# A change to a kernel

A Trainium2 kernel in raw Bass. Each change is traced through the code before it is run; then its result is given, and at the end why.

## The inputs

From the reference program:

~~~python
kernel_name = 'mk_audio_tower_d2_tok_audfeat1024_r4_049f2f'
~~~

The reference program's inputs, by name, type and shape:

~~~text
x: float32 [8, 750, 256]
L0_attn_Wq: float32 [16, 256]
L0_attn_bq: float32 [16]
L0_attn_Wk: float32 [16, 256]
L0_attn_bk: float32 [16]
L0_attn_Wv: float32 [16, 256]
L0_attn_bv: float32 [16]
L0_ffn_w_gate: float32 [704, 256]
L0_ffn_w_up: float32 [704, 256]
L0_ffn_w_down: float32 [256, 704]
L1_attn_attn_circuit_params: float32 [16, 16]
L1_attn_ffn_circuit_params: float32 [16]
L1_attn_w1: float32 [1024, 16]
L1_attn_b1: float32 [1024]
L1_attn_w2: float32 [256, 1024]
L1_attn_b2: float32 [256]
L1_attn_gamma1: float32 [256]
L1_attn_beta1: float32 [256]
L1_attn_gamma2: float32 [256]
L1_attn_beta2: float32 [256]
L1_ffn_Wg: float32 [8, 256]
L1_ffn_routing_bias: float32 [8]
L1_ffn_W1: float32 [8, 682, 256]
L1_ffn_W2: float32 [8, 682, 256]
L1_ffn_W3: float32 [8, 256, 682]
L1_ffn_Ws1: float32 [682, 256]
L1_ffn_Ws2: float32 [682, 256]
L1_ffn_Ws3: float32 [256, 682]
~~~

## The kernel

This version passes the check below. Parts that the changes do not touch are left out, as marked.

~~~python
from contextlib import ExitStack
import concourse.bass as bass
from concourse import mybir
F32 = mybir.dt.float32
F32R = mybir.dt.float32r
I32 = mybir.dt.int32
ALU = mybir.AluOpType
ACT = mybir.ActivationFunctionType
AX = mybir.AxisListType
P = 128
D = 256
KD = D // P
TILES = 24
CT = 4
CHUNKS = TILES // CT
CW = CT * P
TOK = TILES * P
HD = 16
KS = 66
FI = 704
FK = 6
BLK = 16
NF = 1024
FT = NF // P
NJ = TILES // 2
MAXG = 8
QC = 2 * 32 + HD
EXPERTS = 8
TOPK = 4
HID = 682
HK = 6
FULL = (HK - 1) * P
HT = HID - FULL
LOW = P // 2
W12_COLS = 2 * FULL + P + 8
GATE_PARTS = (slice(0, TILES - CT), slice(TILES - CT, TILES))
NORMS = ("x", "y1", "z1", "z2", "y2")
ACT_NORMS = ("y1", "z2")
EPS = 1e-5
W12 = KD * W12_COLS
W3 = HK * D
SLOT = 2 * (W12 + W3)
SCRATCH = 2752
ARENA = TILES * D + 2 * KD * TOK + 2 * SLOT + 2 * HK * CW + W12 + W3 + SCRATCH
ROUND = 1.5 * 2.0 ** 23
TWO_PI_HI = 6.28125
TWO_PI_LO = 0.0019353071795864769
INV_TWO_PI = 0.15915494309189535
HALF_PI = 1.5707963267948966
class Order:
    def __init__(self, eng, sem):
        self.eng, self.sem, self.total, self.base, self.k = eng, sem, 0, 0, 0
    def enter(self, i, per):
        self.base, self.per, self.k = self.total + i * per, per, 0
    def leave(self, rounds):
        assert self.k == self.per, (self.k, self.per)
        self.total += rounds * self.per
        self.base, self.k = self.total, 0
    def step(self, ins, alone=None):
        self.k += 1
        ins.then_inc(self.sem, 1)
        self.eng.wait_ge(self.sem, self.base + self.k)
        if alone is not None:
            self.eng.sem_inc(alone, 1)
    def settle(self):
        self.total += self.k
        self.base, self.k = self.total, 0
def tower(nc, x_rows, x_cols, wqkv, bqkv, w_gu, w_dn, cos_w1, cos_w2, vecs, wg, rbias,
          ident_in, before_in, e_w12, e_w3, out):
    ctx = ExitStack()
    with ctx:
        def sem(name):
            return ctx.enter_context(nc.semaphore(name))
        def sb(name, shape, dt=F32):
            return ctx.enter_context(nc.sbuf_tensor(name, shape, dt))
        ident = sb("ident", [P, P])
        wqkv_sb = sb("wqkv_sb", [P, KD, 3 * HD])
        bqkv_sb = sb("bqkv_sb", [P, 3 * HD])
        vec_sb = sb("vec_sb", [P, 5, D])
        wg_sb = sb("wg_sb", [P, KD, EXPERTS])
        rb_sb = sb("rb_sb", [P, EXPERTS])
        before = sb("before", [P, EXPERTS, EXPERTS])
        neg_half = sb("neg_half", [P, CT])
        norms = {}
        for kind in NORMS:
            norms[kind] = dict(stats=sb(f"stats_{kind}", [P, CT, 6]), mv=sb(f"mv_{kind}", [P, CT, 2]),
                               var_eps=sb(f"var_eps_{kind}", [P, CT]), rstd=sb(f"rstd_{kind}", [P, CT]))
        neg_mean = {kind: sb(f"neg_mean_{kind}", [P, CT]) for kind in ACT_NORMS}
        shift = {kind: sb(f"shift_{kind}", [P, CT]) for kind in ACT_NORMS}
        gates = sb("gates", [P, TILES, EXPERTS])
        weights = sb("weights", [P, TILES, EXPERTS])
        row_top = sb("row_top", [P, TILES])
        half_pi = sb("half_pi", [P, 1])
        to_round = sb("to_round", [P, 2])
        base = -(-nc.sbuf_base // 32) * 32
        sb("arena", [P, ARENA])
        def at(name, word, shape, dt=F32):
            return nc.alloc_sbuf_tensor_at(name, shape, dt, offset=base + 4 * word)
        H0 = 0
        U0 = H0 + TILES * D
        C0 = U0 + 2 * KD * TOK
        R0 = C0 + 2 * SLOT + 2 * HK * CW
        S0 = R0 + W12 + W3
        END = S0 + SCRATCH
        assert END == ARENA
        h = at("h", H0, [P, TILES, D])
        u_hi = at("u_hi", U0, [P, KD, TOK], F32R)
        u_lo = at("u_lo", U0 + KD * TOK, [P, KD, TOK], F32R)
        kT = at("kT", U0, [P, TOK], F32R)
        qT = at("qT", U0 + TOK, [P, TOK], F32R)
        o = C0
        def nxt(name, shape, dt=F32):
            nonlocal o
            n = 1
            for s in shape[1:]:
                n *= s
            t = at(name, o, shape, dt)
            o += -(-n // 8) * 8
            return t
        xT = [nxt(f"xT{i}", [P, KD, CW]) for i in range(2)]
        p_seg = nxt("p_seg", [P, CT, P])
        pT_seg = nxt("pT_seg", [P, CT, P])
        ln1 = nxt("ln1", [P, CT, D])
        ln1T = nxt("ln1T", [P, KD, CW])
        qkv = nxt("qkv", [P, CT, 3 * HD])
        kq_pack = nxt("kq_pack", [P, 2, CT, 3 * HD])
        seg_max = nxt("seg_max", [P, CT])
        seg_sum = nxt("seg_sum", [P, CT])
        seg_rec = nxt("seg_rec", [P, CT])
        v1 = nxt("v1", [P, TILES, HD + 1])
        q_st = nxt("q_st", [P, CW], F32R)
        row_max = nxt("row_max", [P, CT, CHUNKS])
        neg_max = nxt("neg_max", [P, CT])
        neg_max2 = nxt("neg_max2", [P, CT, 2])
        probs = nxt("probs", [P, 2, 2, CW])
        oT = nxt("oT", [P, CW])
        att_rec = nxt("att_rec", [P, CT])
        wq_e = nxt("wq_e", [P, FI])
        wq_t = nxt("wq_t", [P, FI])
        wq_s = nxt("wq_s", [P, 3, 64])
        assert o <= C0 + 2 * SLOT
        raw_ffn = at("raw_ffn", R0, [P, 11 * D + 2 * FI])
        raw_w12 = at("raw_w12", R0, [P, KD, W12_COLS])
        raw_w3 = at("raw_w3", R0 + W12, [P, HK, D])
        o = C0
        wgu = nxt("wgu", [P, KD, 2 * FI])
        wdn = nxt("wdn", [P, FK, D])
        w1p = nxt("w1p", [P, NF], F32R)
        xqT = nxt("xqT", [P, KD, CW])
        hqT = nxt("hqT", [P, FK, P])
        qcT = nxt("qcT", [P, CW], F32R)
        xa = nxt("xa", [P, CT, D])
        assert o <= C0 + SLOT
        o = C0 + 2 * SLOT
        w2s = nxt("w2s", [P, FT, D])
        rT = nxt("rT", [P, FT, 2 * P])
        f_t = [nxt(f"f_t{i}", [P, FI]) for i in range(2)]
        q_s = nxt("q_s", [P, 3, 64])
        qc_pack = nxt("qc_pack", [P, CT, QC])
        ones = nxt("ones", [P, P])
        assert o <= R0, (o, R0)
        o = R0
        t_a = nxt("t_a", [P, CT, D])
        t_b = nxt("t_b", [P, CT, D])
        t_c = nxt("t_c", [P, CT, D])
        x1 = nxt("x1", [P, CT, D])
        assert o <= S0
        o = S0
        xe = nxt("xe", [P, CT, D])
        xc = nxt("xc", [P, CT, D])
        g_t = nxt("g_t", [P, FI])
        assert o <= END
        raw_w1 = at("raw_w1", S0, [P, NF])
        o = C0
        slot = []
        for i in range(2):
            slot.append(dict(
                w12=[nxt(f"w12_{x}{i}", [P, KD, W12_COLS], F32R) for x in ("hi", "lo")],
                w3=nxt(f"w3_{i}", [P, HK, 2, D], F32R)))
        hid = [nxt(f"hid_{x}", [P, HK, CW], F32R) for x in ("hi", "lo")]
        assert o == R0
        raw_shared = (at("raw_shared12", C0 + SLOT + W12, [P, KD, W12_COLS]),
                      at("raw_shared3", C0 + SLOT + 2 * W12, [P, HK, 2, D]))
        o = S0
        act_t = nxt("act_t", [P, 2, CW])
        prod_t = nxt("prod_t", [P, 2, CW])
        gate_rel = nxt("gate_rel", [P, TILES, EXPERTS])
        gate_exp = nxt("gate_exp", [P, TILES, EXPERTS])
        assert o <= END
        o = C0
        beats = nxt("beats", [P, TILES, EXPERTS, EXPERTS])
        ties = nxt("ties", [P, TILES, EXPERTS, EXPERTS])
        assert o <= C0 + KD * 2 * FI + FK * D
        ps = ctx.enter_context(nc.psum_tensor("ps", [P, 8, 512], F32))
        psf = ps[:, :, :].rearrange("p b n -> p (b n)")
        names = """consts_loaded xT0_loaded xT1_loaded rows0_loaded rows1_loaded ffn_loaded w12c_loaded
        raw_loaded stored dve_order act_order stage_done waited neg_half_ready packs_zeroed
        scores_ready negmax_ready probs_ready probsT_ps probsT_ready attn_ready var_ready
        rstd_ready ln_ready lnT_ps lnT_ready qkv_ready packs_ready packsT_ps packsT_ready
        qst_ready max_scores max_free negmax2_ready negT_ps qmax_ready
        st_ready p_ready p_used oT_ready o_ps o_used
        w1p_zeroed wT_ps wT_free w1p_hi w1p_ready xq_ready xqT_ps xqT_ready gu_ready silu_ready gu_used
        hq_ready hqT_ps hqT_ready dn_ready pool_order tc_free turns_ready y1_normed red_ready cos_ready
        qc_ready qcT_ps qcT_ready rel_ps rel_ready w2_ready
        u_ready uT_ps uT_f32 uT_hi gate_ps gate_used gate_rel_ready gate_exp_ready weights_ready
        shared_loaded shared_hi shared_ready w_hi w_split h12_ready silu_done pair_free hid_hi hid_ready acc_ready acc_used""".split()
        names += [f"{what}_{kind}" for kind in NORMS for what in ("var", "rstd")]
        s = {n: sem(n) for n in names}
        block = ctx.enter_context(nc.Block())
        def stage_end(eng, n):
            eng.drain().then_inc(s["stage_done"], 1)
            eng.wait_ge(s["stage_done"], 5 * n)
        def wait_alone(eng, sem, value):
            eng.wait_ge(sem, value)
            eng.sem_inc(s["waited"], 1)
        def mm3(outp, st_hi, st_lo, mv_hi, mv_lo, start, stop):
            nc.tensor.matmul(outp, st_hi, mv_hi, start=start, stop=False)
            nc.tensor.matmul(outp, st_hi, mv_lo, start=False, stop=False)
            return nc.tensor.matmul(outp, st_lo, mv_hi, start=False, stop=stop)
        def segments(eng, scores, step):
            scores(0, 0)
            step(0, 0, True, False, True)
            with eng.Fori(0, CHUNKS // 2 - 1) as k:
                step(2 * k + 1, 1, True, True, True)
                step(2 * k + 2, 0, True, True, True)
            step(CHUNKS - 1, 1, True, True, False)
            step(CHUNKS, 0, False, True, False)
        def attention(eng, step):
            step(0, False, True, True)
            with eng.Fori(1, CHUNKS - 2) as c:
                step(c, True, True, True)
            step(CHUNKS - 2, True, True, False)
            step(CHUNKS - 1, True, False, False)
        def pipeline(eng, step):
            step(0, True, False, False)
            step(1, True, True, False)
            with eng.Fori(2, CHUNKS - 1) as i:
                step(i, True, True, True)
            step(CHUNKS - 1, True, True, True)
            step(CHUNKS, False, True, True)
            step(CHUNKS + 1, False, False, True)
        def x_follows(i, X):
            return X and not (isinstance(i, int) and i == CHUNKS - 1)
        def parts(u, half, c):
            flat3 = lambda t: t[:, :, :].rearrange("p k n -> p (k n)")
            n = W12 // CHUNKS
            w3 = slot[u]["w3"][:, bass.ds(c, 1), half, :].rearrange("p k d -> p (k d)")
            return ((flat3(slot[u]["w12"][half])[:, bass.ds(c * n, n)], flat3(raw_w12)[:, bass.ds(c * n, n)]),
                    (w3, raw_w3[:, bass.ds(c, 1), :].rearrange("p k d -> p (k d)")))
        def each_expert(eng, body):
            body(0, 1, True)
            with eng.Fori(0, EXPERTS // 2 - 1) as i:
                body(2 * i + 1, 0, True)
                body(2 * i + 2, 1, True)
            body(EXPERTS - 1, 0, True)
            body(EXPERTS, 1, False)
        def shared(half):
            return slot[1]["w12"][half][:, :, :], slot[1]["w3"][:, :, half, :]
        def shared_raw():
            return raw_shared[0][:, :, :], raw_shared[1][:, :, 1, :]
        def WT(g):
            if g < 6:
                k, j0 = g // 3, 4 * (g % 3)
                w = min(4, 11 - j0) * P
                return wgu[:, k, j0 * P:j0 * P + w], ps[:, g % 4, 0:w]
            k = 2 * (g - 6)
            return wdn[:, k:k + 2, :], ps[:, g % 4, :].rearrange("p (a n) -> p a n", a=2)
        @block.sync
        def _(sp):
            for dst, src in ((ident, ident_in), (wqkv_sb, wqkv), (bqkv_sb, bqkv), (vec_sb, vecs),
                             (wg_sb, wg), (rb_sb, rbias), (before, before_in)):
                full = tuple(slice(None) for _ in dst.shape)
                sp.dma_start(dst[full], src).then_inc(s["consts_loaded"], 16)
            def load_chunk(c, u):
                sp.dma_start(xT[u][:, :, :], x_cols[bass.ds(c, 1)].rearrange("a p k t -> p (a k) t")).then_inc(s[f"xT{u}_loaded"], 16)
                sp.dma_start(h[:, bass.ds(c * CT, CT), :],
                             x_rows[bass.ds(c, 1)].rearrange("a p t d -> p (a t) d")).then_inc(s[f"rows{u}_loaded"], 16)
# ... lines 278 to 294 left out
            def load_expert(e):
                sp.dma_start(raw_w12[:, :, :], e_w12[bass.ds(e, 1)].rearrange("a p k n -> p (a k) n")).then_inc(s["raw_loaded"], 16)
                sp.dma_start(raw_w3[:, :, :], e_w3[bass.ds(e, 1)].rearrange("a p k n -> p (a k) n")).then_inc(s["raw_loaded"], 16)
# ... lines 298 to 316 left out
            def shifts_before(i, kind):
                if kind == "y1":
                    return 0 if isinstance(i, int) and i == 1 else 2 * i - 3
                return 2 * CHUNKS - 1 if isinstance(i, int) and i == CHUNKS + 1 else 2 * i - 2
            def step(i, X, Y, Z):
                for kind, there, c in (("y1", Y, i - 1), ("z1", Z, i - 2), ("z2", Z, i - 2), ("y2", Y, i - 1),
                                       ("x", x_follows(i, X), i + 1)):
                    if not there:
                        continue
                    nm = norms[kind]
                    pool.wait_ge(s["var_" + kind], c + 1)
                    ins = nc.gpsimd.tensor_tensor(nm["rstd"][:, :], nm["var_eps"][:, :], neg_half[:, :], ALU.pow)
                    if kind in ACT_NORMS:
                        ins.then_inc(s["pool_order"], 1)
                        pool.wait_ge(s["pool_order"], shifts_before(i, kind) + 1)
                        ins = nc.gpsimd.tensor_tensor(shift[kind][:, :], neg_mean[kind][:, :], nm["rstd"][:, :], ALU.mult)
                    ins.then_inc(s["rstd_" + kind], 1)
# ... lines 334 to 338 left out
        def _(act):
            A = nc.scalar.activation
            act.sem_inc(s["packsT_ready"], 1)
            act.wait_ge(s["packs_zeroed"], 1)
            def segment_scores(i, u):
                act.wait_ge(s["negmax_ready"], i + 1)
                for t in range(CT):
                    ins = A(p_seg[:, t, :], ps[:, 0, t * P:(t + 1) * P], ACT.Exp, bias=seg_max[:, t:t + 1],
                            scale=1.0 / 16, accum_out=seg_sum[:, t:t + 1])
                ins.then_inc(s["probs_ready"], 1)
# ... lines 349 to 364 left out
            def place_queries(c):
                A(q_st[0:48, :], qT[0:48, bass.ds(c * CW, CW)].bitcast(F32), ACT.Copy).then_inc(s["qst_ready"], 1)
            def copy_maxima(c):
                act.wait_ge(s["negT_ps"], c + 1)
                A(qT[64:66, bass.ds(c * CW, CW)], ps[0:2, 5, :], ACT.Copy).then_inc(s["qmax_ready"], 1)
# ... lines 370 to 400 left out
            def ffn_steps(c):
                def silu(t):
                    act.wait_ge(s["gu_ready"], CT * c + t + 1)
                    A(g_t[:, :], psf[:, 1024:1024 + FI], ACT.Silu).then_inc(s["silu_ready"], 1)
                def hidden(t):
                    act.wait_ge(s["hqT_ps"], CT * c + t + 1)
                    A(hqT[:, :, :], psf[:, 0:FK * P].rearrange("p (k n) -> p k n", k=FK), ACT.Copy).then_inc(s["hqT_ready"], 1)
                return silu, hidden
            def circuit_steps(c):
                def cosine(j):
                    d = t_c[:, :, :] if j == 0 else t_c[:, :, 0:HD]
                    act.wait_ge(s["red_ready"], 2 * c + j + 1)
                    A(d, d, ACT.Abs).then_inc(s["act_order"], 1)
                    act.wait_ge(s["act_order"], 2 * c + j + 1)
                    A(d, d, ACT.Sin, bias=half_pi[:, :], scale=-1.0).then_inc(s["cos_ready"], 1)
                def relu(j):
                    act.wait_ge(s["rel_ps"], FT * c + j + 1)
                    f = 2 * (j % 4)
                    A(rT[:, f:f + 2, :].rearrange("p f n -> p (f n)"), ps[:, 5 + j % 2, :], ACT.Relu).then_inc(s["rel_ready"], 1)
                return cosine, relu
            def gate_exponentials(n):
                tiles = GATE_PARTS[n]
                act.wait_ge(s["gate_rel_ready"], n + 1)
                A(gate_exp[:, tiles, :], gate_rel[:, tiles, :], ACT.Exp).then_inc(s["gate_exp_ready"], 1)
            def normalise(kind, dst, c):
                act.wait_ge(s["rstd_" + kind], c + 1)
                for t in range(CT):
                    ins = A(dst[:, t, :], h[:, bass.ds(c * CT + t, 1), :].rearrange("p a d -> p (a d)"), ACT.Identity,
                            bias=shift[kind][:, t:t + 1], scale=norms[kind]["rstd"][:, t:t + 1])
                return ins
            def step(i, X, Y, Z):
                silu, hidden = ffn_steps(i)
                cosine, relu = circuit_steps(i - 1)
                y, z = i - 1, i - 2
                if not Y and not X:
                    gate_exponentials(0)
                if X:
                    act.wait_ge(s["xqT_ps"], i + 1)
                    A(xqT[:, :, :], ps[:, 0:2, :], ACT.Copy).then_inc(s["xqT_ready"], 1)
                if Y:
                    normalise("y1", t_a, y).then_inc(s["y1_normed"], 1)
                    if Z:
                        act.wait_ge(s["tc_free"], z + 1)
                    act.wait_ge(s["y1_normed"], y + 1)
                    A(t_c[:, :, :], t_a[:, :, :], ACT.Identity, bias=to_round[:, 0:1], scale=INV_TWO_PI).then_inc(s["turns_ready"], 1)
                    act.wait_ge(s["turns_ready"], 2 * y + 1)
                    A(t_c[:, :, :], t_c[:, :, :], ACT.Identity, bias=to_round[:, 1:2]).then_inc(s["turns_ready"], 1)
                if X:
                    silu(0)
                if Z:
                    normalise("z2", x1, z).then_inc(s["u_ready"], 1)
                if Y:
                    cosine(0)
                if Z:
                    act.wait_ge(s["uT_ps"], z + 1)
                    A(xa[:, :, :].rearrange("p a b -> p (a b)"), psf[:, 5 * 512:7 * 512], ACT.Copy).then_inc(s["uT_f32"], 1)
                    A(u_hi[:, :, bass.ds(z * CW, CW)], ps[:, 5:7, :], ACT.Copy).then_inc(s["uT_hi"], 1)
                if X:
                    silu(1)
                    hidden(0)
                if Y:
                    cosine(1)
                if Y:
                    act.wait_ge(s["qcT_ps"], i)
                    A(qcT[0:QC, :], ps[0:QC, 5, :], ACT.Copy).then_inc(s["qcT_ready"], 1)
                if X:
                    silu(2)
                if Y:
                    relu(0)
                    relu(1)
                    relu(2)
                    relu(3)
                if X:
                    hidden(1)
                    silu(3)
                    hidden(2)
                if Y:
                    relu(4)
                    relu(5)
                if X:
                    hidden(3)
                if Y:
                    relu(6)
                    relu(7)
# ... lines 485 to 488 left out
            def split_hi(x, u, c):
                for dst, src in parts(u, 0, c):
                    ins = A(dst, src, ACT.Copy)
                ins.then_inc(s["w_hi"], 1)
# ... lines 493 to 508 left out
        def _(dve):
            V = nc.vector
# ... lines 511 to 522 left out
            def norm_stats(kind, src, var_sem):
                nm = norms[kind]
                for t in range(CT):
                    ins = V.bn_stats(nm["stats"][:, t, :], src(t))
                od.step(ins, s["waited"])
                for t in range(CT):
                    ins = V.bn_aggr(nm["mv"][:, t, :], nm["stats"][:, t, :])
                od.step(ins)
                if kind in ACT_NORMS:
                    V.tensor_scalar(neg_mean[kind][:, :], nm["mv"][:, :, 0], -1.0, None, ALU.mult)
                V.tensor_scalar(nm["var_eps"][:, :], nm["mv"][:, :, 1], EPS, None, ALU.add).then_inc(s[var_sem], 1)
            def normalise(kind, dst, src, rstd_sem, n):
                nm = norms[kind]
                dve.wait_ge(s[rstd_sem], n)
                for t in range(CT):
                    ins = V.tensor_scalar(dst(t), src(t), nm["mv"][:, t, 0:1], nm["rstd"][:, t:t + 1], ALU.subtract, ALU.mult)
                return ins
            def segment_scores(i, u):
                dve.wait_ge(s["scores_ready"], i + 1)
                od.step(V.reduce_max(seg_rec[:, :], ps[:, 0, :].rearrange("p (a b) -> p a b", a=CT), AX.X))
                V.tensor_scalar(seg_max[:, :], seg_rec[:, :], -1.0 / 16, None, ALU.mult).then_inc(s["negmax_ready"], 1)
            def segment_step(i, u, att, proj, ahead):
                if proj:
                    c = i - 1
                    hp = h[:, bass.ds(c * CT, CT), :]
                    norm_stats("x", lambda t: hp[:, t, :], "var_ready")
                    normalise("x", lambda t: ln1[:, t, :], lambda t: hp[:, t, :], "rstd_ready", c + 1).then_inc(s["ln_ready"], 1)
                if att:
                    dve.wait_ge(s["attn_ready"], i + 1)
                    od.step(V.reciprocal(seg_rec[:, :], seg_sum[:, :]))
                    for t in range(CT):
                        hv = h[:, bass.ds(i * CT + t, 1), :].rearrange("p a d -> p (a d)")
                        ins = V.tensor_scalar(hv, psf[:, 1024 + t * D:1024 + (t + 1) * D], seg_rec[:, t:t + 1], None, ALU.mult)
                    od.step(ins, s["waited"])
                if ahead:
                    segment_scores(i + 1, 1 - u)
                if proj:
                    dve.wait_ge(s["qkv_ready"], c + 1)
                    od.step(V.tensor_tensor(qkv[:, :, :], ps[:, 6, 0:CT * 48].rearrange("p (t n) -> p t n", t=CT),
                                            bqkv_sb[:, :].unsqueeze(1).to_broadcast([P, CT, 48]), ALU.add))
                    q, k = qkv[:, :, 0:HD], qkv[:, :, HD:2 * HD]
                    qp, kp = kq_pack[:, 0], kq_pack[:, 1]
                    V.tensor_copy(qp[:, :, 0:HD].bitcast(F32R), q)
                    V.tensor_copy(kp[:, :, 0:HD].bitcast(F32R), k)
                    V.tensor_copy(qp[:, :, HD:2 * HD].bitcast(F32R), q)
                    V.tensor_copy(v1[:, bass.ds(c * CT, CT), 0:HD], qkv[:, :, 2 * HD:3 * HD])
                    od.step(V.tensor_copy(kp[:, :, 2 * HD:3 * HD].bitcast(F32R), k))
                    V.tensor_tensor(qp[:, :, 2 * HD:3 * HD], q, qp[:, :, 0:HD], ALU.subtract)
                    V.tensor_tensor(kp[:, :, HD:2 * HD], k, kp[:, :, 0:HD], ALU.subtract).then_inc(s["packs_ready"], 1)
            segment_scores(0, 0)
            segment_step(0, 0, True, False, True)
            od.settle()
            with dve.Fori(0, CHUNKS // 2 - 1) as k:
                od.enter(k, 2 * 7)
                segment_step(2 * k + 1, 1, True, True, True)
                segment_step(2 * k + 2, 0, True, True, True)
            od.leave(CHUNKS // 2 - 1)
            segment_step(CHUNKS - 1, 1, True, True, False)
            segment_step(CHUNKS, 0, False, True, False)
            od.settle()
            stage_end(dve, 1)
            def quantise(dst, src, e, cc, sc, nb, eng_od):
                v = lambda t: t.rearrange("p (b k) -> p b k", k=BLK)
                am, scl, rec = sc[:, 0, 0:nb], sc[:, 1, 0:nb], sc[:, 2, 0:nb]
                wide = lambda t: t.unsqueeze(2).to_broadcast([P, nb, BLK])
                eng_od.step(V.tensor_reduce(am, v(src), AX.X, ALU.max, apply_absolute_value=True))
                V.tensor_scalar(scl, am, 1.0 / 6, 1e-12, ALU.mult, ALU.max)
                eng_od.step(V.tensor_scalar(rec, am, (1.0 + 2.0 ** -22) / 6, 1e-12, ALU.mult, ALU.max))
                eng_od.step(V.reciprocal(am, rec))
                eng_od.step(V.tensor_tensor(v(dst), v(src), wide(am), ALU.mult))
                eng_od.step(V.tensor_scalar(e.bitcast(I32), dst.bitcast(I32), 0x7F800000, None, ALU.bitwise_and))
                eng_od.step(V.tensor_scalar(cc, e, 1.0, 1.5 * 2.0 ** 22, ALU.max, ALU.mult))
                eng_od.step(V.tensor_tensor(e, dst, cc, ALU.add))
                eng_od.step(V.tensor_tensor(e, e, cc, ALU.subtract))
                return V.tensor_tensor(v(dst), v(e), wide(scl), ALU.mult)
            dve.sem_inc(s["max_free"], 2)
            def maxima(c, g):
                for n in range(3 * g, 3 * g + 3):
                    t, kc = n // CHUNKS, n % CHUNKS
                    dve.wait_ge(s["max_scores"], c * 3 * MAXG + n + 1)
                    V.reduce_max(row_max[:, t, kc:kc + 1], ps[:, 6 + n % 2, :], AX.X).then_inc(s["max_free"], 1)
            def negate_maxima(c):
                dve.wait_ge(s["max_free"], (c + 1) * 3 * MAXG + 2)
                od.step(V.tensor_reduce(neg_max[:, :], row_max[:, :, :], AX.X, ALU.max, negate=True))
                od.step(V.tensor_copy(neg_max2[:, :, 0:1].bitcast(F32R), neg_max[:, :].unsqueeze(2)))
                V.tensor_tensor(neg_max2[:, :, 1:2], neg_max[:, :].unsqueeze(2), neg_max2[:, :, 0:1], ALU.subtract).then_inc(s["negmax2_ready"], 1)
            def add_attention(c):
                dve.wait_ge(s["o_ps"], c + 1)
                o4 = ps[:, 5, 0:CT * 17].rearrange("p (t n) -> p t n", t=CT)
                od.step(V.reciprocal(att_rec[:, :].unsqueeze(2), o4[:, :, HD:HD + 1]))
                for t in range(CT):
                    hv = h[:, bass.ds(c * CT + t, 1), :].rearrange("p a (g d) -> p (a g) d", d=HD)
                    ins = V.scalar_tensor_tensor(hv, o4[:, t, 0:HD].unsqueeze(1).to_broadcast([P, HD, HD]),
                                                 att_rec[:, t:t + 1], hv, ALU.mult, ALU.add)
                ins.then_inc(s["o_used"], 1)
            def attend(c, prev, ahead, place):
                if ahead:
                    maxima(c + 1, 0)
                if prev:
                    add_attention(c - 1)
                if ahead:
                    for g in range(1, MAXG):
                        maxima(c + 1, g)
                    negate_maxima(c + 1)
                part = raw_ffn[:, bass.ds(c * FI, FI)]
                od.step(quantise(part, part, wq_e[:, 0:FI], wq_t[:, 0:FI], wq_s, FI // BLK, od), s["waited"])
            for g in range(MAXG):
                maxima(0, g)
            negate_maxima(0)
            dve.wait_ge(s["ffn_loaded"], 32)
            attend(0, False, True, True)
            od.settle()
            with dve.Fori(1, CHUNKS - 2) as c:
                od.enter(c - 1, 12)
                attend(c, True, True, True)
            od.leave(CHUNKS - 3)
            attend(CHUNKS - 2, True, True, False)
            attend(CHUNKS - 1, True, False, False)
            add_attention(CHUNKS - 1)
            od.settle()
            stage_end(dve, 2)
            V.memset(w1p[0:96, :].bitcast(F32), 0.0).then_inc(s["w1p_zeroed"], 1)
            V.memset(ones[0:1, :], 1.0)
            od.step(V.memset(qc_pack[:, :, :], 0.0))
            V.memset(qc_pack[:, :, HD:HD + 1], 1.0)
            V.memset(qc_pack[:, :, 32 + HD:33 + HD], 1.0)
            dve.wait_ge(s["w1p_hi"], 3)
            V.tensor_tensor(w1p[32:33 + HD, :], raw_w1[32:33 + HD, :], w1p[32:33 + HD, :].bitcast(F32), ALU.subtract).then_inc(s["w1p_ready"], 1)
            dve.wait_ge(s["w1p_ready"], 1)
            od.settle()
            flat = lambda t: t[:, :, :].rearrange("p a b -> p (a b)")
            tiles = lambda b: lambda t: b[:, t, :]
            def product(c, t):
                n = CT * c + t
                f = f_t[t % 2][:, :]
                dve.wait_ge(s["silu_ready"], n + 1)
                V.tensor_tensor(f, g_t[:, :], psf[:, 1024 + FI:1024 + 2 * FI], ALU.mult).then_inc(s["gu_used"], 1)
                dve.wait_ge(s["gu_used"], n + 2)
                ins = quantise(f, f, flat(xe)[:, 0:FI], flat(xc)[:, 0:FI], q_s, FI // BLK, od)
                if t > 0:
                    ins = add_down(c, t - 1)
                ins.then_inc(s["hq_ready"], 1)
            def add_down(c, t):
                wait_alone(dve, s["dn_ready"], CT * c + t + 1)
                hv = h[:, bass.ds(c * CT + t, 1), :].rearrange("p a d -> p (a d)")
                return V.tensor_tensor(hv, psf[:, 768:1024], hv, ALU.add)
            def less_turns(dst, turns, src, tmp):
                od.step(V.scalar_tensor_tensor(tmp, turns, -TWO_PI_HI, src, ALU.mult, ALU.add))
                V.scalar_tensor_tensor(dst, turns, -TWO_PI_LO, tmp, ALU.mult, ALU.add).then_inc(s["red_ready"], 1)
            def gate_softmax(n):
                tiles = GATE_PARTS[n]
                nt = tiles.stop - tiles.start
                g, w, top = gates[:, tiles, :], weights[:, tiles, :], row_top[:, tiles]
                wide, square = [P, nt, EXPERTS], [P, nt, EXPERTS, EXPERTS]
                g_j, g_e = g.unsqueeze(2).to_broadcast(square), g.unsqueeze(3).to_broadcast(square)
                b, e = beats[:, tiles, :, :], ties[:, tiles, :, :]
                dve.wait_ge(s["gate_used"], CHUNKS - 1 + n)
                od.step(V.reduce_max(top, g, AX.X))
                V.tensor_tensor(gate_rel[:, tiles, :], g, top.unsqueeze(2).to_broadcast(wide), ALU.subtract).then_inc(s["gate_rel_ready"], 1)
                V.tensor_tensor(b, g_j, g_e, ALU.is_gt)
                od.step(V.tensor_tensor(e, g_j, g_e, ALU.is_equal))
                od.step(V.tensor_tensor(e, e, before[:, :, :].unsqueeze(1).to_broadcast(square), ALU.mult))
                od.step(V.tensor_tensor(b, b, e, ALU.add))
                od.step(V.reduce_sum(w, b, AX.X))
                od.step(V.tensor_scalar(w, w, TOPK - 0.5, None, ALU.is_lt))
                dve.wait_ge(s["gate_exp_ready"], n + 1)
                od.step(V.tensor_tensor(w, w, gate_exp[:, tiles, :], ALU.mult))
                od.step(V.reduce_sum(top, w, AX.X))
                od.step(V.reciprocal(top, top))
                V.tensor_tensor(w, w, top.unsqueeze(2).to_broadcast(wide), ALU.mult).then_inc(s["weights_ready"], 1)
                dve.wait_ge(s["weights_ready"], n + 1)
            def running_products(z, c, j):
                dve.wait_ge(s["cos_ready"], 2 * c + j + 1)
                for w in (1, 2, 4, 8):
                    runs = z.rearrange("p g (r e) -> p g r e", e=2 * w)
                    if z.shape[1] > CT:
                        runs = z.rearrange("p g (r e) -> p (g r) e", e=2 * w)
                        upper, last = runs[:, :, w:2 * w], runs[:, :, w - 1:w]
                    else:
                        upper, last = runs[:, :, :, w:2 * w], runs[:, :, :, w - 1:w]
                    od.step(V.tensor_tensor(upper, upper, last.to_broadcast(list(upper.shape)), ALU.mult))
            def affine_norm(kind, dst, src, gamma, beta, c, read_sem=None):
                nm = norms[kind]
                dve.wait_ge(s["rstd_" + kind], c + 1)
                for t in range(CT):
                    ins = V.scalar_tensor_tensor(dst[:, t, :], src[:, t, :], nm["mv"][:, t, 0:1], vec_sb[:, gamma, :], ALU.subtract, ALU.mult)
                if read_sem is not None:
                    ins.then_inc(s[read_sem], 1)
                    dve.wait_ge(s[read_sem], c + 1)
                else:
                    od.step(ins)
                for t in range(CT):
                    ins = V.scalar_tensor_tensor(dst[:, t, :], dst[:, t, :], nm["rstd"][:, t:t + 1], vec_sb[:, beta, :], ALU.mult, ALU.add)
                return ins
            def step(i, X, Y, Z):
                y, z = i - 1, i - 2
                hx, hy, hz = (h[:, bass.ds(c * CT, CT), :] if there else None for c, there in ((i, X), (y, Y), (z, Z)))
                if X:
                    od.step(normalise("x", tiles(xa), tiles(hx), "rstd_x", i + 1))
                    ins = quantise(flat(xa), flat(xa), flat(xe), flat(xc), q_s, 64, od)
                    if not Y:
                        ins.then_inc(s["xq_ready"], 1)
                if Y:
                    ins = add_down(y, CT - 1)
                    if X:
                        ins.then_inc(s["xq_ready"], 1)
                        dve.wait_ge(s["xq_ready"], i + 1)
                    else:
                        od.step(ins)
                    norm_stats("y1", tiles(hy), "var_y1")
                if Z:
                    dve.wait_ge(s["w2_ready"], CT * z + CT)
                    for a, bank in ((0, 7), (2, 5)):
                        ins = V.tensor_tensor(t_c[:, a:a + 2, :], ps[:, bank, :].rearrange("p (t d) -> p t d", t=2), x1[:, a:a + 2, :], ALU.add)
                    od.step(ins, s["waited"])
                    norm_stats("z1", tiles(t_c), "var_z1")
                if isinstance(i, int) and i == 0:
                    for n, (hi, lo, raw) in enumerate(zip(shared(0), shared(1), shared_raw())):
                        dve.wait_ge(s["shared_hi"], n + 1)
                        V.tensor_tensor(lo, raw, hi.bitcast(F32), ALU.subtract).then_inc(s["shared_ready"], 1)
                if Z:
                    od.step(affine_norm("z1", x1, t_c, 2, 3, z, "tc_free"))
                    od.step(V.tensor_tensor(hz, hz, x1[:, :, :], ALU.add), s["waited"])
                    norm_stats("z2", tiles(hz), "var_z2")
                if Y:
# ... lines 748 to 755 left out
                if Z:
                    dve.wait_ge(s["uT_hi"], z + 1)
                    cols = bass.ds(z * CW, CW)
                    V.tensor_tensor(u_lo[:, :, cols], flat(xa).rearrange("p (k n) -> p k n", k=KD), u_hi[:, :, cols].bitcast(F32), ALU.subtract)
                cs = t_c[:, :, 0:HD]
                if Y:
                    od.step(affine_norm("y2", x1, t_c, 0, 1, y))
                    od.step(V.tensor_scalar(cs, x1[:, :, 0:HD], INV_TWO_PI, ROUND, ALU.mult, ALU.add))
                    od.step(V.tensor_scalar(cs, cs, ROUND, None, ALU.subtract))
                    less_turns(cs, cs, x1[:, :, 0:HD], t_b[:, :, 0:HD])
                if Z:
# ... lines 767 to 769 left out
                if Y:
                    running_products(cs, y, 1)
                    V.tensor_copy(qc_pack[:, :, 0:HD].bitcast(F32R), cs)
                    od.step(V.tensor_copy(qc_pack[:, :, 32:32 + HD].bitcast(F32R), cs))
                    V.tensor_tensor(qc_pack[:, :, 64:64 + HD], cs, qc_pack[:, :, 0:HD], ALU.subtract).then_inc(s["qc_ready"], 1)
                for t in range(1, CT):
                    if t == 2 and x_follows(i, X):
# ... lines 777 to 779 left out
            def chunk_stats(c):
                norm_stats("x", tiles(h[:, bass.ds(c * CT, CT), :]), "var_x")
            chunk_stats(0)
            step(0, True, False, False)
            step(1, True, True, False)
            od.settle()
            with dve.Fori(2, CHUNKS - 1) as i:
# ... lines 787 to 789 left out
            step(CHUNKS - 1, True, True, True)
            step(CHUNKS, False, True, True)
            gate_softmax(0)
            step(CHUNKS + 1, False, False, True)
            od.settle()
            stage_end(dve, 3)
            dve.sem_inc(s["pair_free"], 2)
            gate_softmax(1)
            def split_lo(u, c):
                for (dst, src), (hi, _) in zip(parts(u, 1, c), parts(u, 0, c)):
                    ins = V.tensor_tensor(dst, src, hi.bitcast(F32), ALU.subtract)
                ins.then_inc(s["w_split"], 1)
            def expert(x, u, then_split):
                with dve.Fori(0, CHUNKS) as c:
                    m = x * CHUNKS + c
                    for k in range(HK):
# ... lines 806 to 814 left out
                        dve.wait_ge(s["hid_hi"], n + 1)
                        V.tensor_tensor(lo, prod_t[0:r, k % 2, :], hid[0][0:r, k, :].bitcast(F32), ALU.subtract).then_inc(s["hid_ready"], 1)
                    if then_split:
                        dve.wait_ge(s["w_hi"], m + 1)
# ... lines 819 to 834 left out
        def _(pe):
            M = nc.tensor.matmul
            def T(outp, in_, rows=P):
                return nc.tensor.transpose(outp, in_, ident[0:rows, 0:rows])
            pe.wait_ge(s["consts_loaded"], 16 * 7)
            pe.sem_inc(s["p_used"], 2)
            def segment_scores(i, u):
                loads = 16 * (i // 2 + 1) if isinstance(i, int) else 8 * (i + 2 - u)
                pe.wait_ge(s[f"xT{u}_loaded"], loads)
                pe.wait_ge(s[f"rows{u}_loaded"], loads)
                for t in range(CT):
                    for k in range(KD):
                        x = xT[u][:, k, t * P:(t + 1) * P]
                        ins = M(ps[:, 0, t * P:(t + 1) * P], x, x, start=k == 0, stop=k == KD - 1)
                ins.then_inc(s["scores_ready"], 1)
# ... lines 850 to 884 left out
            def for_maxima(c, n):
                t, kc = n // CHUNKS, n % CHUNKS
                pe.wait_ge(s["max_free"], c * 3 * MAXG + n + 1)
                M(ps[:, 6 + n % 2, :], q_st[0:48, t * P:(t + 1) * P], kT[0:48, kc * CW:(kc + 1) * CW],
                  start=True, stop=True).then_inc(s["max_scores"], 1)
            def transpose_maxima(c):
                pe.wait_ge(s["negmax2_ready"], c + 1)
                for t in range(CT):
                    ins = T(ps[0:2, 5, t * P:(t + 1) * P], neg_max2[:, t, :])
                ins.then_inc(s["negT_ps"], 1)
            def scores(c, j):
                for a in range(2):
                    kt = 2 * j + a
                    ins = M(ps[:, 2 * (j % 2) + a, :], kT[0:KS, kt * P:(kt + 1) * P],
                            qT[0:KS, bass.ds(c * CW, CW)], start=True, stop=True)
                ins.then_inc(s["st_ready"], 1)
            def transpose_output(c):
                pe.wait_ge(s["o_used"], c + 1)
                wait_alone(pe, s["oT_ready"], c + 1)
                for t in range(CT):
                    ins = T(ps[:, 5, t * 17:(t + 1) * 17], oT[0:17, t * P:(t + 1) * P], 17)
                ins.then_inc(s["o_ps"], 1)
            def attend(c, prev, ahead, place):
                if ahead:
                    pe.wait_ge(s["qst_ready"], c + 2)
                for j in range(NJ):
                    if j < NJ - 1:
                        scores(c, j + 1)
                    elif ahead:
                        pe.wait_ge(s["qmax_ready"], c + 2)
                        scores(c + 1, 0)
                    if j < MAXG and ahead:
                        for_maxima(c + 1, 3 * j)
                        for_maxima(c + 1, 3 * j + 1)
                    if j == MAXG + 1 and ahead:
                        transpose_maxima(c + 1)
                    if j == 0 and prev:
                        transpose_output(c - 1)
                    pe.wait_ge(s["p_ready"], c * NJ + j + 1)
                    for a in range(2):
                        kt = 2 * j + a
                        ins = M(ps[0:17, 4, :], v1[:, kt, :], probs[:, j % 2, a, :], start=kt == 0, stop=kt == TILES - 1)
                        if a == 0 and j < MAXG and ahead:
                            for_maxima(c + 1, 3 * j + 2)
                    ins.then_inc(s["p_used"], 1)
            pe.wait_ge(s["qst_ready"], 1)
            for n in range(3 * MAXG):
                for_maxima(0, n)
            transpose_maxima(0)
            pe.wait_ge(s["qmax_ready"], 1)
            scores(0, 0)
            attention(pe, attend)
            transpose_output(CHUNKS - 1)
            stage_end(pe, 2)
            for g in range(9):
                if g >= 4:
                    pe.wait_ge(s["wT_free"], g - 3)
                if g < 6:
                    k, j0 = g // 3, 4 * (g % 3)
                    for j in range(j0, min(j0 + 4, 11)):
                        ins = T(ps[:, g % 4, (j - j0) * P:(j - j0 + 1) * P], raw_ffn[:, j * D + k * P:j * D + (k + 1) * P])
                else:
                    for a in range(2):
                        k = 2 * (g - 6) + a
                        r = min(P, FI - k * P)
                        for n in range(2):
                            c0 = 11 * D + n * FI + k * P
                            ins = T(ps[0:r, g % 4, a * D + n * P:a * D + (n + 1) * P], raw_ffn[:, c0:c0 + r])
                ins.then_inc(s["wT_ps"], 1)
            pe.wait_ge(s["wT_free"], 9)
            def ffn_steps(c):
                def gate_up(t):
                    tt = slice(t * P, (t + 1) * P)
                    pe.wait_ge(s["gu_used"], CT * c + t + 1)
                    for b in range(3):
                        w = min(512, 2 * FI - 512 * b)
                        for k in range(KD):
                            ins = M(ps[:, 2 + b, 0:w], xqT[:, k, tt], wgu[:, k, 512 * b:512 * b + w],
                                    start=k == 0, stop=k == KD - 1)
                    ins.then_inc(s["gu_ready"], 1)
                def hidden(t):
                    pe.wait_ge(s["hq_ready"], CT * c + t + 1)
                    for k in range(FK):
                        r = min(P, FI - k * P)
                        ins = T(psf[0:r, k * P:(k + 1) * P], f_t[t % 2][:, k * P:k * P + r])
                    ins.then_inc(s["hqT_ps"], 1)
                def down(t):
                    pe.wait_ge(s["hqT_ready"], CT * c + t + 1)
                    for k in range(FK):
                        r = min(P, FI - k * P)
                        ins = M(psf[:, 768:1024], hqT[0:r, k, :], wdn[0:r, k, :], start=k == 0, stop=k == FK - 1)
                    ins.then_inc(s["dn_ready"], 1)
                return gate_up, hidden, down
            def circuit_steps(c):
                def rel(j):
                    if j >= 2:
                        pe.wait_ge(s["rel_ready"], FT * c + j - 1)
                    for a in range(2):
                        f = 2 * (j % 4) + a
                        ins = M(ps[:, 5 + j % 2, a * 256:(a + 1) * 256], w1p[0:QC, f * P:(f + 1) * P],
                                qcT[0:QC, (j // 4) * 256:(j // 4 + 1) * 256], start=True, stop=True)
                    ins.then_inc(s["rel_ps"], 1)
                def w2(n):
                    hf, t = n // 2, n % 2
                    pe.wait_ge(s["rel_ready"], FT * c + 4 * hf + 4)
                    if n == 0 and (not isinstance(c, int) or c > 0):
                        pe.wait_ge(s["gate_used"], c)
                    o = ps[:, (7, 5)[hf], t * D:(t + 1) * D]
                    for f in range(FT):
                        M(o, rT[:, f, t * P:(t + 1) * P], w2s[:, f, :], start=f == 0, stop=False)
                    M(o, ones[0:1, :], vec_sb[0:1, 4, :], start=False, stop=True).then_inc(s["w2_ready"], 1)
                return rel, w2
            def step(i, X, Y, Z):
                gate_up, hidden, down = ffn_steps(i)
                rel, w2 = circuit_steps(i - 1)
                z = i - 2
                if X:
                    pe.wait_ge(s["xq_ready"], i + 1)
                    for k in range(KD):
                        for t in range(CT):
                            ins = T(ps[:, k, t * P:(t + 1) * P], xa[:, t, k * P:(k + 1) * P])
                    ins.then_inc(s["xqT_ps"], 1)
                if X:
                    pe.wait_ge(s["xqT_ready"], i + 1)
                    gate_up(0)
                if Z:
                    pe.wait_ge(s["u_ready"], z + 1)
                    for k in range(KD):
                        for t in range(CT):
                            ins = T(ps[:, 5 + k, t * P:(t + 1) * P], x1[:, t, k * P:(k + 1) * P])
                    ins.then_inc(s["uT_ps"], 1)
                if X:
                    gate_up(1)
                if Z:
                    pe.wait_ge(s["uT_f32"], z + 1)
                    uTc = xa[:, :, :].rearrange("p a b -> p (a b)").rearrange("p (k n) -> p k n", k=KD)
                    for t in range(CT):
                        for k in range(KD):
                            ins = M(ps[:, 7, t * EXPERTS:(t + 1) * EXPERTS], uTc[:, k, t * P:(t + 1) * P], wg_sb[:, k, :],
                                    start=k == 0, stop=k == KD - 1)
                    ins.then_inc(s["gate_ps"], 1)
                if X:
                    hidden(0)
                    down(0)
                if Y:
                    pe.wait_ge(s["qc_ready"], i)
                    if Z:
                        pe.wait_ge(s["uT_hi"], z + 1)
                    for t in range(CT):
                        ins = T(ps[0:QC, 5, t * P:(t + 1) * P], qc_pack[:, t, :])
                    ins.then_inc(s["qcT_ps"], 1)
                if X:
                    gate_up(2)
                if Y:
                    pe.wait_ge(s["qcT_ready"], i)
                    for j in range(4):
                        rel(j)
                if X:
                    hidden(1)
                    gate_up(3)
                    down(1)
                if Y:
                    w2(0)
                if X:
                    hidden(2)
                    down(2)
                if Y:
                    w2(1)
                    rel(4)
                    rel(5)
                if X:
                    hidden(3)
                    down(3)
                if Y:
                    rel(6)
                    rel(7)
                    w2(2)
                    w2(3)
            pipeline(pe, step)
            stage_end(pe, 3)
            def expert(x, u, then_split):
                w = slot[u]
                if isinstance(x, int) and x == 0:
                    pe.wait_ge(s["shared_ready"], 2)
                else:
                    wait_alone(pe, s["w_split"], x * CHUNKS)
                with pe.Fori(0, CHUNKS) as c:
                    m = x * CHUNKS + c
                    cols = bass.ds(c * CW, CW)
                    for k in range(HK):
                        pe.wait_ge(s["pair_free"], m * HK + k + 1)
                        for v in range(2 if k < HK - 1 else 1):
                            for d in range(KD):
                                a0 = v * FULL + k * P if k < HK - 1 else 2 * FULL
                                a = slice(a0, a0 + P)
                                ins = mm3(ps[:, 2 * (k % 2) + v, :], w["w12"][0][:, d, a], w["w12"][1][:, d, a],
                                          u_hi[:, d, cols], u_lo[:, d, cols], d == 0, d == KD - 1)
                        ins.then_inc(s["h12_ready"], 1)
                    pe.wait_ge(s["acc_used"], m * 2 * CT + 1)
                    for k in range(HK):
                        pe.wait_ge(s["hid_ready"], m * HK + k + 1)
                        for t in range(CT):
                            tt = slice(t * P, (t + 1) * P)
                            hi_lo = w["w3"][:, k, :, :].rearrange("p a d -> p (a d)")
                            ins = M(ps[:, 4 + t, :], hid[0][:, k, tt], hi_lo, start=k == 0, stop=k == HK - 1)
                            if k < HK - 1:
                                M(ps[:, 4 + t, 0:D], hid[1][:, k, tt], w["w3"][:, k, 0, :], start=False, stop=False)
                    ins.then_inc(s["acc_ready"], 1)
            each_expert(pe, expert)
def kernel(**inputs):
    import numpy as np
# ... lines 1096 to 1100 left out
    B, S, _ = f("x").shape
# ... lines 1102 to 1107 left out
    def by_k(w, k):
        return c(w.reshape(k, P, -1).transpose(1, 0, 2))
    def wide(*vs):
        return c(np.broadcast_to(np.stack(vs)[None], (P, len(vs), vs[0].shape[-1])))
    def expert(w1, w2, w3):
        w12 = np.zeros((D, W12_COLS), np.float32)
        tail = 2 * FULL
        w12[:, :FULL], w12[:, FULL:tail] = w1[:FULL].T, w2[:FULL].T
        w12[:, tail:tail + HT], w12[:, tail + LOW:tail + LOW + HT] = w1[FULL:].T, w2[FULL:].T
        wo = np.zeros((HK * P, D), np.float32)
        wo[:HID] = w3.T
        wo[FULL + LOW:FULL + LOW + HT] = w3.T[FULL:]
        return by_k(w12, KD), by_k(wo, HK)
# ... lines 1121 to 1125 left out
    arrays = dict(
# ... lines 1127 to 1131 left out
        ident_in=np.eye(P, dtype=np.float32),
        before_in=c(np.broadcast_to(np.tril(np.ones((EXPERTS, EXPERTS), np.float32), -1), (P, EXPERTS, EXPERTS))),
        e_w12=np.stack([w for w, _ in ex]), e_w3=np.stack([w for _, w in ex]))
    nc = bacc.Bacc("TRN2", target_bir_lowering=False, num_devices=1)
    args = []
    for n, a in arrays.items():
        arrays[n] = a = c(a)
        args.append(nc.dram_tensor(n, a.shape, mb.dt.from_np(a.dtype), kind="ExternalInput").ap())
    out = nc.dram_tensor("out", (CHUNKS, P, CT, D), F32, kind="ExternalOutput").ap()
# ... lines 1141 to 1144 left out
~~~

## The check

Each version is built for the chip and then run in the instruction-level simulator with its race detector on. The run must end, and the outputs must be finite and agree with the reference within bounds. A version can fail by a data race, a semaphore race, a deadlock, NaN or inf, wrong values, a read of memory that it has not written, or a refusal by the build. The simulator fills memory that was never written with NaN and refuses most reads of bytes that still belong to an earlier tile.

## Change 1, to the kernel above

~~~diff
--- before.py
+++ after.py
@@ -40,7 +40,7 @@
 W12 = KD * W12_COLS
 W3 = HK * D
 SLOT = 2 * (W12 + W3)
-SCRATCH = 2752
+SCRATCH = 3008
 ARENA = TILES * D + 2 * KD * TOK + 2 * SLOT + 2 * HK * CW + W12 + W3 + SCRATCH
 ROUND = 1.5 * 2.0 ** 23
 TWO_PI_HI = 6.28125
@@ -157,7 +157,7 @@
         f_t = [nxt(f"f_t{i}", [P, FI]) for i in range(2)]
         q_s = nxt("q_s", [P, 3, 64])
         qc_pack = nxt("qc_pack", [P, CT, QC])
-        ones = nxt("ones", [P, P])
+        ones = nxt("ones", [P, P], F32R)
         assert o <= R0, (o, R0)
         o = R0
         t_a = nxt("t_a", [P, CT, D])
@@ -169,6 +169,7 @@
         xe = nxt("xe", [P, CT, D])
         xc = nxt("xc", [P, CT, D])
         g_t = nxt("g_t", [P, FI])
+        b2_pack = nxt("b2_pack", [P, D], F32R)
         assert o <= END
         raw_w1 = at("raw_w1", S0, [P, NF])
         o = C0
@@ -642,8 +643,12 @@
             od.settle()
             stage_end(dve, 2)
             V.memset(w1p[0:96, :].bitcast(F32), 0.0).then_inc(s["w1p_zeroed"], 1)
-            V.memset(ones[0:1, :], 1.0)
+            V.memset(ones[0:64, :].bitcast(F32), 0.0)
+            V.tensor_copy(b2_pack[0:64, :], vec_sb[0:64, 4, :])
             od.step(V.memset(qc_pack[:, :, :], 0.0))
+            for row in (0, 32):
+                V.memset(ones[row:row + 1, :].bitcast(F32), 1.0)
+            V.tensor_tensor(b2_pack[32:33, :], vec_sb[32:33, 4, :], b2_pack[32:33, :].bitcast(F32), ALU.subtract)
             V.memset(qc_pack[:, :, HD:HD + 1], 1.0)
             V.memset(qc_pack[:, :, 32 + HD:33 + HD], 1.0)
             dve.wait_ge(s["w1p_hi"], 3)
@@ -992,7 +997,7 @@
                     o = ps[:, (7, 5)[hf], t * D:(t + 1) * D]
                     for f in range(FT):
                         M(o, rT[:, f, t * P:(t + 1) * P], w2s[:, f, :], start=f == 0, stop=False)
-                    M(o, ones[0:1, :], vec_sb[0:1, 4, :], start=False, stop=True).then_inc(s["w2_ready"], 1)
+                    M(o, ones[0:64, :], b2_pack[0:64, :], start=False, stop=True).then_inc(s["w2_ready"], 1)
                 return rel, w2
             def step(i, X, Y, Z):
                 gate_up, hidden, down = ffn_steps(i)
~~~

### Trace

1. The hunks in order.
 - `SCRATCH` goes from 2752 to 3008 words, so `ARENA` and `END` grow by 256 words.
 - `ones` becomes F32R, same shape [128,128].
 - `b2_pack` [128,256] F32R is new, after `g_t` in the S0 region.
 - DVE after stage 2: `ones[0:64]` is zeroed, `b2_pack[0:64]` is copied from `vec_sb[0:64, 4]`, rows 0 and 32 of `ones` are set to 1.0, and `b2_pack[32:33]` becomes a difference.
 - PE `w2`: the closing matmul takes `ones[0:64]` and `b2_pack[0:64]` in place of `ones[0:1]` and `vec_sb[0:1, 4]`. Banks 7 and 5 and `w2_ready` stay.

2. Does the larger arena fit?
 - W12_COLS = 2·640+128+8 = 1416, W12 = 2832, W3 = 1536, SLOT = 8736.
 - ARENA = 6144 + 12288 + 17472 + 6144 + 4368 + 3008 = 49424 words, which is 197696 bytes.
 - Small tensors, each rounded up to 32 bytes: 512+384+192+5120+64+32+256+32, norms 5·192 = 960, neg_mean and shift 128, gates and weights 1536, row_top 96, half_pi and to_round 64. The sum is 9376.
 - The total is 207072 bytes against about 208 KiB, the usable size the Trainium skill's SBUF page gives for trn2 after the descriptor scratch. About 5,700 bytes remain, so the 1024 added bytes fit.

3. Do the layout asserts hold?
 - From S0: xe 1024, xc 1024, g_t 704, together 2752, then b2_pack 256, giving 3008 = SCRATCH. `assert o <= END` holds with equality, and `END == ARENA` holds because both use SCRATCH.
 - The group with `ones`: 2048+2048+1408+192+320+128 = 6144 = 2·HK·CW, so `o == R0`, unchanged. F32R takes four bytes like F32, since `nxt` counts words either way.

4. Does another name lie over `b2_pack`, words 2752 to 3008 of S0?
 - `raw_w1` covers 0 to 1024.
 - The expert-stage names are `act_t` 1024, `prod_t` 1024, `gate_rel` 192 and `gate_exp` 192, ending at 2432.
 - `raw_ffn` and `raw_w12` start at R0, and `raw_w3` at R0 + W12, ending at S0. `raw_ffn` has 2816+1408 = 4224 words, below the 4368 before S0.
 - No printed name reaches the new bytes, so no earlier or later tile disturbs them.

5. Does another name lie over `ones`, now 64 rows high?
 - Its columns are the last 128 words before R0, and they alias the end of `hid_lo` in the expert stage. Stages 1 and 2 assert their temporaries end by C0+2·SLOT.
 - The hid writes come after `stage_end(dve, 3)`. PE's last `w2` comes before `stage_end(pe, 3)`, and that helper drains PE and then waits for all five engines. The bytes are free by then.

6. Are the DVE operations ordered among themselves?
 - Sequence: memset `ones[0:64]`, copy to `b2_pack`, then `od.step(V.memset(qc_pack...))`, then the row memsets and the subtract.
 - The Trainium skill's VectorE page warns that the pipeline drain alone does not make a same-engine read after write safe; a semaphore is needed. The question is whether the step on a third instruction covers the two before it.
 - `step` does `ins.then_inc(self.sem, 1)` and `wait_ge(self.sem, self.base + self.k)` on the last of the three. The Trainium skill gives VectorE a strict FIFO queue, so completion of the third stands for the two before it.
 - Hence the row memsets (write after write on `ones`) and the read of `b2_pack[32:33]` come after that wait.
 - The subtract writes in place at the same addresses on one partition, one row of 256 words. It has no half-offset overlap of the kind that spoils 2×_2P copies, and a two-source op does not use that mode.

7. Does the count in `od` move? Only the existing `od.step` remains in this block, one step before `od.settle()`. The new instructions carry no increments. Every later base is as before.

8. Is `vec_sb` loaded when DVE reads it?
 - PE waits `consts_loaded` ≥ 16·7 = 112, the full count of all seven loads. PE passes stage ends 1 and 2, and DVE has passed stage 2 when the copy runs. So the load is ordered before the read.
 - `wide` broadcasts each vector over P partitions, so rows 0 and 32 of `vec_sb[:, 4]` both hold the bias.

9. Are the values right?
 - After the copy, every row of `b2_pack[0:64]` is the F32R-rounded bias, hi. Row 32 then becomes bias − hi, called lo.
 - `ones` is 1.0 in rows 0 and 32 and 0.0 in the other 62 rows, over all 128 columns.
 - The product is 1·hi + 1·lo + 62 terms of 0·hi, all finite, which is the bias to better than single F32R rounding. For t=0, hf=0 it lands in bank 7 columns 0 to 255; for n=3 in bank 5 columns 256 to 511.
 - Every byte of rows 0 to 63 of both operands is written before use, so no unwritten NaN enters through a zero weight.

10. Are the operands legal?
 - Both are F32R, so the matmul does not mix dtypes between stationary and moving. K is 64, output is 128×256 within one bank. `for_maxima` runs F32R with 48 rows, and `rel` runs F32R with a 256-column output, so neither size is exotic.
 - The preceding matmuls of the group are F32. PSUM accumulates in fp32 by the Trainium skill's TensorE page, so an F32R term adds to them. Only the first has `start`, so the bits on those columns are set.
 - Could the builder object that an F32R operand was written through a `.bitcast(F32)` memset? `w1p[0:96]` is filled that way, its rows 17 to 31 are never rewritten by the printed subtract, and `rel` reads `w1p[0:QC]` as F32R. The values 0.0 and 1.0 are exact in either format.
 - The `b2_pack` copy and subtract write F32R directly. The subtract's two SBUF inputs both start at partition 32, the same quadrant, so the VectorE hang condition does not arise.

11. Does PE see finished operands?
 - `w2(0)` waits `rel_ready` ≥ FT·c+4. Relu waits `rel_ps`, `rel` waits `qcT_ready`, ACT waits `qcT_ps`, and PE's transposes wait `qc_ready`.
 - DVE increments `qc_ready` after the setup block, which itself ended with a wait on `w1p_ready`. Chunk 0 is thus ordered; chunks 3 and 5 only read the same constants again.
 - Nothing printed writes either buffer between chunks. The left-out lines of `step` are not judged.

12. Weighing. No fault was met. The riskiest new access is PE's read of `b2_pack[0:64]` with row 32 rewritten in place. `od.step(V.memset(qc_pack[:, :, :], 0.0))` closes its write order, and the `qc_ready` chain closes the read. The remaining doubt is the mixed F32 and F32R accumulation group at the build. The forecast is a pass.

Verdict before the run: it passes the check (chance of passing: 87 in 100).

### Result

The version passed the check.

## Why change 1 passed

A near version failed with a data race:

~~~text
RaceCondition: Single-core race (core 0)
READ(raw_ffn_76) without proper synchronization with prior op WRITE(b2_pack_97) which is DVE instruction #430, but this READ is only synchronized with DVE instructions through #428.
Prior Instruction I-2181 : DVE TensorCopy out=[dt.float32r@b2_pack_97_set:[[256, 64], [1, 256]]] in=[dt.float32@vec_sb_set+1024:[[1280, 64], [1, 256]]] 
Current Instruction I-5326 :  PE Matmult out=[dt.float32@ps_set+128:[[4096, 128], [1, 128]]] in=[dt.float32@ident_set:[[128, 128], [1, 128]], dt.float32@raw_ffn_76_set+4032:[[4224, 128], [1, 128]]] start_tensor_calc=True stop_tensor_calc=True is_transpose=True tile_size=(128, 128) tile_position=(0, 0) 
~~~

From that version to this one:

~~~diff
--- before.py
+++ after.py
@@ -41,5 +41,5 @@
 W3 = HK * D
 SLOT = 2 * (W12 + W3)
-SCRATCH = 2752
+SCRATCH = 3008
 ARENA = TILES * D + 2 * KD * TOK + 2 * SLOT + 2 * HK * CW + W12 + W3 + SCRATCH
 ROUND = 1.5 * 2.0 ** 23
@@ -165,5 +165,4 @@
         t_c = nxt("t_c", [P, CT, D])
         x1 = nxt("x1", [P, CT, D])
-        b2_pack = nxt("b2_pack", [P, D], F32R)
         assert o <= S0
         o = S0
@@ -171,4 +170,5 @@
         xc = nxt("xc", [P, CT, D])
         g_t = nxt("g_t", [P, FI])
+        b2_pack = nxt("b2_pack", [P, D], F32R)
         assert o <= END
         raw_w1 = at("raw_w1", S0, [P, NF])
~~~

The version holds because `b2_pack` has words of its own. In the S0 group `xe`, `xc` and `g_t` take 1024+1024+704 = 2752 words. `b2_pack` then fills 2752 to 3008, which equals the new `SCRATCH`, so `assert o <= END` holds. `raw_ffn` starts at R0 and has 11·256+2·704 = 4224 words, while S0 = R0+4368; it cannot reach the pack.

The near version placed `b2_pack` after `x1`, at R0+4·1024 = R0+4096, so it covered 4096 to 4352 and its first 128 words were also the last 128 of `raw_ffn`. DVE writes the pack straight after `stage_end(dve, 2)`. PE passes the same barrier and only then transposes `raw_ffn`: for g=8, a=0, n=1, `c0 = 11 * D + n * FI + k * P` is 2816+704+512 = 4032, and 128 columns from there reach 4160. That is the `raw_ffn_76_set+4032` read in the message, against the TensorCopy from `vec_sb` into `b2_pack`. The message gives the rule: PE was ordered with DVE only through #428, and the copy is #430.

Within DVE, `od.step(V.memset(qc_pack[:, :, :], 0.0))` separates the copy from the in-place subtract. The `qc_ready` chain through `qcT_ps`, `rel_ready` orders the PE read.

The trace in hindsight. The forecast was right. Step 4 decided it: it set the end of `raw_ffn`, 4224 words, below the 4368 before S0, which rules out the overlap the near version had. Recounting gives the same arena (49424 words, 197696 bytes), small tensors (9376 bytes), slack (about 5,700 bytes) and `ones` group (6144 words). Step 6 went from a strict FIFO queue to completion of earlier instructions, which is an inference; the race detector accepted it. The result also settles, for build and simulator, the doubt of step 12 about F32 and F32R matmuls in one accumulation group. It settles nothing about the chip. Step 11 left the unprinted lines of `step` open.

To carry over. When a new tensor is placed in an arena of overlapping names, compare its word range with every name that another engine may still read after the last barrier before its first write.
